# Semaphore rework of the pipelined DLRM/CIN kernel: initial credits for the loop semaphores, one semaphore for both spill streams, and a different gate on the index reload

A Trainium2 kernel in raw Bass, reviewed for correctness before it was run.

## The reference

~~~python
import numpy as np
import jax
import jax.numpy as jnp
def _softmax(x, axis=-1):
    return jax.nn.softmax(x, axis=axis)
def _gelu(x):
    return jax.nn.gelu(x, approximate=True)
def _silu(x):
    return jax.nn.silu(x)
def _sigmoid(x):
    return jax.nn.sigmoid(x)
def _layernorm(x, axis=-1, eps=1e-05):
    m = jnp.mean(x, axis=axis, keepdims=True)
    v = jnp.var(x, axis=axis, keepdims=True)
    return (x - m) / jnp.sqrt(v + eps)
def _scatter_add(tgt, idx, src, axis=0):
    return tgt.at[idx].add(src)
def _segment_sum(src, seg, n):
    return jax.ops.segment_sum(src, seg, n)
kernel_name = 'mk_dlrm_tower_d1_rec_r8_5b49fd'
def setup_inputs(seed: int=0):
    np.random.seed(seed)
    _w = jnp.asarray
    def _rec_inputs():
        import jax
        import jax.numpy as jnp
        _tk = jax.random.key(seed)
        dense_ctx = jax.random.normal(jax.random.fold_in(_tk, 190), (512, 16), jnp.float32)
        ids = jnp.stack([jax.random.randint(jax.random.fold_in(_tk, 200 + f), (512,), 0, v, jnp.int32) for f, v in enumerate([12500, 125000, 1000, 12500, 125000, 1250, 12500, 1250, 12500, 125000, 1250, 1000, 1000, 1000, 12500, 1000, 1250, 1250, 12500, 1250, 12500, 1000, 1250, 1250, 12500, 1000, 1000, 1000, 1250, 1000, 1000, 1000])], axis=1)
        tbl_0 = 0.05 * jax.random.normal(jax.random.fold_in(_tk, 500 + 0), (12500, 64), jnp.float32)
        tbl_1 = 0.05 * jax.random.normal(jax.random.fold_in(_tk, 500 + 1), (125000, 64), jnp.float32)
        tbl_2 = 0.05 * jax.random.normal(jax.random.fold_in(_tk, 500 + 2), (1000, 64), jnp.float32)
        tbl_3 = 0.05 * jax.random.normal(jax.random.fold_in(_tk, 500 + 3), (12500, 64), jnp.float32)
        tbl_4 = 0.05 * jax.random.normal(jax.random.fold_in(_tk, 500 + 4), (125000, 64), jnp.float32)
        tbl_5 = 0.05 * jax.random.normal(jax.random.fold_in(_tk, 500 + 5), (1250, 64), jnp.float32)
        tbl_6 = 0.05 * jax.random.normal(jax.random.fold_in(_tk, 500 + 6), (12500, 64), jnp.float32)
        tbl_7 = 0.05 * jax.random.normal(jax.random.fold_in(_tk, 500 + 7), (1250, 64), jnp.float32)
        tbl_8 = 0.05 * jax.random.normal(jax.random.fold_in(_tk, 500 + 8), (12500, 64), jnp.float32)
        tbl_9 = 0.05 * jax.random.normal(jax.random.fold_in(_tk, 500 + 9), (125000, 64), jnp.float32)
        tbl_10 = 0.05 * jax.random.normal(jax.random.fold_in(_tk, 500 + 10), (1250, 64), jnp.float32)
        tbl_11 = 0.05 * jax.random.normal(jax.random.fold_in(_tk, 500 + 11), (1000, 64), jnp.float32)
        tbl_12 = 0.05 * jax.random.normal(jax.random.fold_in(_tk, 500 + 12), (1000, 64), jnp.float32)
        tbl_13 = 0.05 * jax.random.normal(jax.random.fold_in(_tk, 500 + 13), (1000, 64), jnp.float32)
        tbl_14 = 0.05 * jax.random.normal(jax.random.fold_in(_tk, 500 + 14), (12500, 64), jnp.float32)
        tbl_15 = 0.05 * jax.random.normal(jax.random.fold_in(_tk, 500 + 15), (1000, 64), jnp.float32)
        tbl_16 = 0.05 * jax.random.normal(jax.random.fold_in(_tk, 500 + 16), (1250, 64), jnp.float32)
        tbl_17 = 0.05 * jax.random.normal(jax.random.fold_in(_tk, 500 + 17), (1250, 64), jnp.float32)
        tbl_18 = 0.05 * jax.random.normal(jax.random.fold_in(_tk, 500 + 18), (12500, 64), jnp.float32)
        tbl_19 = 0.05 * jax.random.normal(jax.random.fold_in(_tk, 500 + 19), (1250, 64), jnp.float32)
        tbl_20 = 0.05 * jax.random.normal(jax.random.fold_in(_tk, 500 + 20), (12500, 64), jnp.float32)
        tbl_21 = 0.05 * jax.random.normal(jax.random.fold_in(_tk, 500 + 21), (1000, 64), jnp.float32)
        tbl_22 = 0.05 * jax.random.normal(jax.random.fold_in(_tk, 500 + 22), (1250, 64), jnp.float32)
        tbl_23 = 0.05 * jax.random.normal(jax.random.fold_in(_tk, 500 + 23), (1250, 64), jnp.float32)
        tbl_24 = 0.05 * jax.random.normal(jax.random.fold_in(_tk, 500 + 24), (12500, 64), jnp.float32)
        tbl_25 = 0.05 * jax.random.normal(jax.random.fold_in(_tk, 500 + 25), (1000, 64), jnp.float32)
        tbl_26 = 0.05 * jax.random.normal(jax.random.fold_in(_tk, 500 + 26), (1000, 64), jnp.float32)
        tbl_27 = 0.05 * jax.random.normal(jax.random.fold_in(_tk, 500 + 27), (1000, 64), jnp.float32)
        tbl_28 = 0.05 * jax.random.normal(jax.random.fold_in(_tk, 500 + 28), (1250, 64), jnp.float32)
        tbl_29 = 0.05 * jax.random.normal(jax.random.fold_in(_tk, 500 + 29), (1000, 64), jnp.float32)
        tbl_30 = 0.05 * jax.random.normal(jax.random.fold_in(_tk, 500 + 30), (1000, 64), jnp.float32)
        tbl_31 = 0.05 * jax.random.normal(jax.random.fold_in(_tk, 500 + 31), (1000, 64), jnp.float32)
        _rk = jax.random.fold_in(_tk, 7)
        W_top1 = 0.0606339 * jax.random.normal(jax.random.fold_in(_tk, 801), (272, 512), jnp.float32)
        W_top2 = 0.0441942 * jax.random.normal(jax.random.fold_in(_tk, 802), (512, 256), jnp.float32)
        W_top3 = 0.0625 * jax.random.normal(jax.random.fold_in(_tk, 803), (256, 1), jnp.float32)
        b_top1 = jnp.zeros((512,), jnp.float32)
        b_top2 = jnp.zeros((256,), jnp.float32)
        return (dense_ctx, ids, tbl_0, tbl_1, tbl_2, tbl_3, tbl_4, tbl_5, tbl_6, tbl_7, tbl_8, tbl_9, tbl_10, tbl_11, tbl_12, tbl_13, tbl_14, tbl_15, tbl_16, tbl_17, tbl_18, tbl_19, tbl_20, tbl_21, tbl_22, tbl_23, tbl_24, tbl_25, tbl_26, tbl_27, tbl_28, tbl_29, tbl_30, tbl_31, W_top1, b_top1, W_top2, b_top2, W_top3)
    dense_ctx, ids, tbl_0, tbl_1, tbl_2, tbl_3, tbl_4, tbl_5, tbl_6, tbl_7, tbl_8, tbl_9, tbl_10, tbl_11, tbl_12, tbl_13, tbl_14, tbl_15, tbl_16, tbl_17, tbl_18, tbl_19, tbl_20, tbl_21, tbl_22, tbl_23, tbl_24, tbl_25, tbl_26, tbl_27, tbl_28, tbl_29, tbl_30, tbl_31, W_top1, b_top1, W_top2, b_top2, W_top3 = _rec_inputs()
    def _L0_rec_setup():
        import jax, jax.numpy as jnp
        import numpy as np
        B, NF, EMB = (256, 32, 64)
        FEAT_MAP_DIM = [128, 128, 128]
        key = jax.random.key(seed)
        ks = jax.random.split(key, 7)
        inp = jax.random.normal(ks[0], (B, NF, EMB), dtype=jnp.float32)
        in_chs = [NF * NF, FEAT_MAP_DIM[0] // 2 * NF, FEAT_MAP_DIM[1] // 2 * NF]
        params = {}
        for i, (ic, oc) in enumerate(zip(in_chs, FEAT_MAP_DIM)):
            bound = 1.0 / np.sqrt(ic)
            params[f'W{i}'] = jax.random.uniform(ks[1 + 2 * i], (oc, ic), jnp.float32, -bound, bound)
            params[f'b{i}'] = jax.random.uniform(ks[2 + 2 * i], (oc,), jnp.float32, -bound, bound)
        return {'inp': inp, **params}
    _L0_rec_all = _L0_rec_setup()
    _L0_rec_in = {k: v for k, v in _L0_rec_all.items() if k in ('W0', 'b0', 'W1', 'b1', 'W2', 'b2')}
    del _L0_rec_all
    return {'dense_ctx': dense_ctx, 'ids': ids, 'tbl_0': tbl_0, 'tbl_1': tbl_1, 'tbl_2': tbl_2, 'tbl_3': tbl_3, 'tbl_4': tbl_4, 'tbl_5': tbl_5, 'tbl_6': tbl_6, 'tbl_7': tbl_7, 'tbl_8': tbl_8, 'tbl_9': tbl_9, 'tbl_10': tbl_10, 'tbl_11': tbl_11, 'tbl_12': tbl_12, 'tbl_13': tbl_13, 'tbl_14': tbl_14, 'tbl_15': tbl_15, 'tbl_16': tbl_16, 'tbl_17': tbl_17, 'tbl_18': tbl_18, 'tbl_19': tbl_19, 'tbl_20': tbl_20, 'tbl_21': tbl_21, 'tbl_22': tbl_22, 'tbl_23': tbl_23, 'tbl_24': tbl_24, 'tbl_25': tbl_25, 'tbl_26': tbl_26, 'tbl_27': tbl_27, 'tbl_28': tbl_28, 'tbl_29': tbl_29, 'tbl_30': tbl_30, 'tbl_31': tbl_31, 'W_top1': W_top1, 'b_top1': b_top1, 'W_top2': W_top2, 'b_top2': b_top2, 'W_top3': W_top3, 'L0_rec_W0': _L0_rec_in['W0'], 'L0_rec_b0': _L0_rec_in['b0'], 'L0_rec_W1': _L0_rec_in['W1'], 'L0_rec_b1': _L0_rec_in['b1'], 'L0_rec_W2': _L0_rec_in['W2'], 'L0_rec_b2': _L0_rec_in['b2']}
def reference(dense_ctx, ids, tbl_0, tbl_1, tbl_2, tbl_3, tbl_4, tbl_5, tbl_6, tbl_7, tbl_8, tbl_9, tbl_10, tbl_11, tbl_12, tbl_13, tbl_14, tbl_15, tbl_16, tbl_17, tbl_18, tbl_19, tbl_20, tbl_21, tbl_22, tbl_23, tbl_24, tbl_25, tbl_26, tbl_27, tbl_28, tbl_29, tbl_30, tbl_31, W_top1, b_top1, W_top2, b_top2, W_top3, L0_rec_W0, L0_rec_b0, L0_rec_W1, L0_rec_b1, L0_rec_W2, L0_rec_b2):
    import jax
    import jax.numpy as jnp
    def _L0_rec_ref(inp, W0, b0, W1, b1, W2, b2):
        import jax, jax.numpy as jnp
        import numpy as np
        B, NF, EMB = (256, 32, 64)
        FEAT_MAP_DIM = [128, 128, 128]
        nf = inp.shape[1]
        Ws, bs = ([W0, W1, W2], [b0, b1, b2])
        h = inp
        outs = []
        n_layers = len(Ws)
        for i, (W, b) in enumerate(zip(Ws, bs)):
            O, Hj = (W.shape[0], h.shape[1])
            Wr = W.reshape(O, Hj, nf)
            nxt = jnp.einsum('bjk,bzk,ojz->bok', h, inp, Wr) + b[None, :, None]
            if i != n_layers - 1:
                h, o = (nxt[:, :O // 2], nxt[:, O // 2:])
            else:
                o = nxt
            outs.append(o)
        out = jnp.concatenate(outs, axis=1)
        return jnp.sum(out, axis=2)
    e = jnp.stack([tbl_0[ids[:, 0]], tbl_1[ids[:, 1]], tbl_2[ids[:, 2]], tbl_3[ids[:, 3]], tbl_4[ids[:, 4]], tbl_5[ids[:, 5]], tbl_6[ids[:, 6]], tbl_7[ids[:, 7]], tbl_8[ids[:, 8]], tbl_9[ids[:, 9]], tbl_10[ids[:, 10]], tbl_11[ids[:, 11]], tbl_12[ids[:, 12]], tbl_13[ids[:, 13]], tbl_14[ids[:, 14]], tbl_15[ids[:, 15]], tbl_16[ids[:, 16]], tbl_17[ids[:, 17]], tbl_18[ids[:, 18]], tbl_19[ids[:, 19]], tbl_20[ids[:, 20]], tbl_21[ids[:, 21]], tbl_22[ids[:, 22]], tbl_23[ids[:, 23]], tbl_24[ids[:, 24]], tbl_25[ids[:, 25]], tbl_26[ids[:, 26]], tbl_27[ids[:, 27]], tbl_28[ids[:, 28]], tbl_29[ids[:, 29]], tbl_30[ids[:, 30]], tbl_31[ids[:, 31]]], axis=1)
    z = _L0_rec_ref(e, L0_rec_W0, L0_rec_b0, L0_rec_W1, L0_rec_b1, L0_rec_W2, L0_rec_b2)
    z = z.reshape(z.shape[0], -1)
    h = jnp.concatenate([z, dense_ctx], axis=1)
    h = jnp.maximum(h @ W_top1 + b_top1, 0.0)
    h = jnp.maximum(h @ W_top2 + b_top2, 0.0)
    y = h @ W_top3
    return y
_drawn_inputs = setup_inputs
def setup_inputs(seed=0):
    import zlib
    import numpy as np
    out = dict(_drawn_inputs(seed))
    spreads = {'b_top1': (0.0, 0.509), 'b_top2': (0.0, 0.1)}
    factors = {'tbl_0': 8.0,
     'tbl_1': 8.0,
     'tbl_2': 8.0,
     'tbl_3': 8.0,
     'tbl_4': 8.0,
     'tbl_5': 8.0,
     'tbl_6': 8.0,
     'tbl_7': 8.0,
     'tbl_8': 8.0,
     'tbl_9': 8.0,
     'tbl_10': 8.0,
     'tbl_11': 8.0,
     'tbl_12': 8.0,
     'tbl_13': 8.0,
     'tbl_14': 8.0,
     'tbl_15': 8.0,
     'tbl_16': 8.0,
     'tbl_17': 8.0,
     'tbl_18': 8.0,
     'tbl_19': 8.0,
     'tbl_20': 8.0,
     'tbl_21': 8.0,
     'tbl_22': 8.0,
     'tbl_23': 8.0,
     'tbl_24': 8.0,
     'tbl_25': 8.0,
     'tbl_26': 8.0,
     'tbl_27': 8.0,
     'tbl_28': 8.0,
     'tbl_29': 8.0,
     'tbl_30': 8.0,
     'tbl_31': 8.0,
     'L0_rec_W0': 3.111,
     'L0_rec_W1': 8.0,
     'L0_rec_W2': 8.0}
    for name, (base, spread) in spreads.items():
        noise = np.random.default_rng([zlib.crc32(name.encode()), seed]).standard_normal(out[name].shape)
        drawn = base * np.exp(spread * noise) if base else spread * noise
        out[name] = jnp.asarray(drawn.astype(out[name].dtype))
    for name, factor in factors.items():
        out[name] = (out[name] * factor).astype(out[name].dtype)
    return out
~~~

## The kernel before

This version passed the check below.

~~~python
from contextlib import ExitStack
import concourse.bass as bass
from concourse import mybir
FP32 = mybir.dt.float32
INT32 = mybir.dt.int32
ALU = mybir.AluOpType
ACT = mybir.ActivationFunctionType
B, NF, K = 512, 32, 64
C = 64
P = 128
DENSE = 16
GROUPS = B // P
TILES = 16
STEPS = B // 2 // TILES
QUARTERS = 4
FQ = NF // QUARTERS
PAIRS = NF * (NF + 1) // 2
COLS = PAIRS + NF
HALFCOLS = COLS // 2
CHUNKS = [(c, min(P, PAIRS - c)) for c in range(0, PAIRS, P)]
NCH = len(CHUNKS)
LOT = 4
BANK = 512
G1COLS, G0COLS = TILES * NF, 2 * (TILES // 4) * NF
KEEP = G1COLS + G0COLS
SLOTS = 4
FIRST_LOOKUPS = STEPS - QUARTERS
def pair_at(z):
    return 32 * z if z < 16 else 33 * (31 - z) + 1
def g2_segments():
    out = []
    for z in range(NF):
        low = min(z, 16)
        if low:
            out.append((z, pair_at(0) + z, 32, 0, low))
        if z > 16:
            out.append((z, pair_at(16) + z, -33, 16, z - 16))
        out.append((z, pair_at(z) + z, 1, z, NF - z))
    return out
def dlrm_tower(nc, dense_ctx, ids, tables, W_top1, b_top1, W_top2, b_top2, W_top3,
               W0, b0, W1, b1, W2, b2, y_out):
    ctx = ExitStack()
    with ctx:
        def sb(name, shape, dt=FP32):
            return ctx.enter_context(nc.sbuf_tensor(name, shape, dt))
        def ps(name, shape):
            return ctx.enter_context(nc.psum_tensor(name, shape, FP32))
        def sem(name):
            return ctx.enter_context(nc.semaphore(name))
        XCOLS, PCOLS = GROUPS * NF * K, TILES * COLS
        xp = sb("xp", [P, XCOLS + PCOLS])
        XT = xp[:, 0:XCOLS].rearrange("p (g z s) -> p g z s", g=GROUPS, z=NF)
        PX = xp[:, XCOLS:XCOLS + PCOLS].rearrange("p (t c) -> p t c", t=TILES)
        T_flat = sb("T_sb", [P, TILES * COLS])
        T_sb = T_flat[:, :].rearrange("p (t c) -> p t c", t=TILES)
        PT = sb("PT", [P, SLOTS, BANK])
        E_q = sb("E_q", [P, FQ, K])
        H_sb = sb("H_sb", [P, 2, BANK])
        H_bd = sb("H_bd", [P, TILES, P])
        W1_bd = sb("W1_bd", [P, NF, P])
        b1_bd = sb("b1_bd", [P, P])
        W0T = sb("W0T", [P, NCH, C])
        G2_flat = sb("G2_sb", [P, NF * B // 2])
        G2_sb = G2_flat[:, :].rearrange("p (y s) -> p y s", y=NF)
        kept = sb("kept", [P, KEEP])
        ident = sb("ident", [P, P])
        ids_0 = sb("ids_0", [P, NF], INT32)
        ids_g = sb("ids_g", [P, NF], INT32)
        Wt1 = sb("Wt1", [P, 2, 512])
        Wt1d = sb("Wt1d", [DENSE, 512])
        Wt2 = sb("Wt2", [P, 4, 256])
        Wt3 = sb("Wt3", [P, 2])
        dT = sb("dT", [DENSE, B])
        b0_col = sb("b0_col", [P, 1])
        zb = sb("zb", [P, 2])
        zb64 = sb("zb64", [P, 2])
        bt1 = sb("bt1", [P, 4])
        bt2 = sb("bt2", [P, 2])
        raw = XCOLS
        W0_raw = xp[:, raw:raw + 1024].rearrange("p (i z) -> p i z", z=NF)
        W1_raw = xp[:, raw + 1024:raw + 3072].rearrange("p (i z) -> p i z", z=NF)
        W2_raw = xp[:, raw + 3072:raw + 5120].rearrange("p (i z) -> p i z", z=NF)
        W0_sym = xp[0:C, raw + 5120:raw + 5120 + PAIRS]
        d_raw = xp[:, raw + 5888:raw + 5888 + GROUPS * DENSE].rearrange("p (g d) -> p g d", g=GROUPS)
        E_0 = G2_flat[:, 0:NF * K].rearrange("p (z k) -> p z k", z=NF)
        W2T_new = T_flat[:, 0:4096].rearrange("p (y o) -> p y o", y=NF)
        W0z_new = T_flat[:, 4096:6144].rearrange("p (y o) -> p y o", y=NF)
        W1h_new = T_flat[:, 6144:8192].rearrange("p (z o) -> p z o", z=NF)
        W2T = xp[:, 0:4096].rearrange("p (y o) -> p y o", y=NF)
        G01 = xp[:, 4096:4096 + STEPS * KEEP].rearrange("p (n c) -> p n c", n=STEPS)
        G1_all = G01[:, :, 0:G1COLS].rearrange("p n (z t) -> p n z t", z=NF)
        G0_all = G01[:, :, G1COLS:KEEP].rearrange("p n (h y q) -> p n h y q", h=2, y=NF)
        W0z = PT[:, :, :].rearrange("p a b -> p (a b)").rearrange("p (y o) -> p y o", y=NF)
        W1h = H_bd[:, :, :].rearrange("p a b -> p (a b)").rearrange("p (z o) -> p z o", z=NF)
        zA = T_flat[:, 0:512]
        zB = T_flat[:, 512:1024]
        h1 = T_flat[:, 1024:3072].rearrange("p (m b) -> p m b", m=4)
        h2 = T_flat[:, 3072:4096].rearrange("p (m b) -> p m b", m=2)
        y_sb = T_flat[0:1, 4096:4608]
        weights_out = nc.dram_tensor("weights_out", [P, 8192], FP32, kind="Internal").ap()
        kept_out = nc.dram_tensor("kept_out", [STEPS, P, KEEP], FP32, kind="Internal").ap()
        psT = ps("psT", [P, 4, BANK])
        psP = ps("psP", [P, 2, BANK])
        psH = ps("psH", [P, BANK])
        psG = ps("psG", [P, BANK])
        small_in = sem("small_in")
        w0_in, w1_in, w2_in = sem("w0_in"), sem("w1_in"), sem("w2_in")
        ids0_in, idsg_in = sem("ids0_in"), sem("idsg_in")
        zeroed = sem("zeroed")
        w0_sym = sem("w0_sym")
        zb_ready = sem("zb_ready")
        w_tr = sem("w_tr")
        w_evac = sem("w_evac")
        w_spilled = sem("w_spilled")
        first_rows = [sem(f"first_rows{q}") for q in range(QUARTERS)]
        rows_in = sem("rows_in")
        lookups_begun = sem("lookups_begun")
        x_tr = sem("x_tr")
        x_evac = sem("x_evac")
        px_ready = sem("px_ready")
        p_tr = sem("p_tr")
        p_evac = sem("p_evac")
        p_used = sem("p_used")
        h_evac = sem("h_evac")
        h_tr = sem("h_tr")
        hbd_ready = sem("hbd_ready")
        t_ready = sem("t_ready")
        t_evac = sem("t_evac")
        g0_ready = sem("g0_ready")
        g0_evac = sem("g0_evac")
        g1_kept = sem("g1_kept")
        kept_sent = sem("kept_sent")
        g2_ready = sem("g2_ready")
        g2_evac = sem("g2_evac")
        w2t_in, w0z_in, w1h_in, g01_in = sem("w2t_in"), sem("w0z_in"), sem("w1h_in"), sem("g01_in")
        z0_ready, z1_ready, z2_ready = sem("z0_ready"), sem("z1_ready"), sem("z2_ready")
        z_evac = sem("z_evac")
        h1_ready, h1_evac = sem("h1_ready"), sem("h1_evac")
        h2_ready, h2_evac = sem("h2_ready"), sem("h2_evac")
        y_ready, y_evac, y_sent = sem("y_ready"), sem("y_evac"), sem("y_sent")
        LOTS = 2 * 2 * NCH
        N_ZERO = 3
        W_BANKS = NF // 4 + NF // 8 + NF // 4 + 2
        SMALL = 13
        block = ctx.enter_context(nc.Block())
        @block.sync
        def _(sp):
            sp.dma_start(ids_0[:, :], ids[0:P, :]).then_inc(ids0_in, 16)
            sp.dma_start(W0_raw.rearrange("p i z -> p (i z)"), W0).then_inc(w0_in, 16)
            sp.dma_start(W1_raw.rearrange("p i z -> p (i z)"), W1).then_inc(w1_in, 16)
            sp.dma_start(W2_raw.rearrange("p i z -> p (i z)"), W2).then_inc(w2_in, 16)
            sp.dma_start(d_raw, dense_ctx.rearrange("(g p) d -> p g d", p=P)).then_inc(w2_in, 16)
            sp.dma_start(Wt1[:, :, :], W_top1[0:2 * P, :].rearrange("(a p) n -> p a n", p=P)).then_inc(small_in, 16)
            sp.dma_start(Wt1d[:, :], W_top1[2 * P:2 * P + DENSE, :]).then_inc(small_in, 16)
            sp.dma_start(Wt2[:, :, :], W_top2.rearrange("(a p) n -> p a n", p=P)).then_inc(small_in, 16)
            sp.dma_start(Wt3[:, :], W_top3.rearrange("(a p) o -> p (a o)", p=P),
                         allow_slow_non_contiguous=True).then_inc(small_in, 16)
            sp.dma_start(bt1[:, :], b_top1.rearrange("(m p) -> p m", p=P),
                         allow_slow_non_contiguous=True).then_inc(small_in, 16)
            sp.dma_start(bt2[:, :], b_top2.rearrange("(m p) -> p m", p=P),
                         allow_slow_non_contiguous=True).then_inc(small_in, 16)
            for lot in range(2):
                sp.dma_start(b0_col[C * lot:C * lot + C, :], b0[0:C].unsqueeze(1)).then_inc(small_in, 16)
            sp.dma_start(zb[0:C, 0:1], b0[C:P].unsqueeze(1)).then_inc(small_in, 16)
            sp.dma_start(zb[C:P, 0:1], b1[C:P].unsqueeze(1)).then_inc(small_in, 16)
            sp.dma_start(zb[:, 1:2], b2.unsqueeze(1)).then_inc(small_in, 16)
            sp.wait_ge(zeroed, N_ZERO)
            for h in range(2):
                sp.dma_start(b1_bd[C * h:C * h + C, C * h:C * h + C],
                             b1[0:C].unsqueeze(0).broadcast_to([C, C])).then_inc(small_in, 16)
            sp.wait_ge(w_evac, W_BANKS)
            sp.dma_start(weights_out, T_flat[:, 0:8192]).then_inc(w_spilled, 16)
            with sp.Fori(0, STEPS) as n:
                sp.wait_ge(g1_kept, n + 1)
                sp.wait_ge(g0_evac, n + 1)
                sp.dma_start(kept_out[bass.ds(n, 1), :, :].rearrange("a p c -> (a p) c"), kept[:, :])\
                  .then_inc(kept_sent, 16)
            sp.wait_ge(w_spilled, 16)
            sp.wait_ge(p_used, LOTS // 2 * STEPS)
            sp.dma_start(W0z.rearrange("p y o -> p (y o)"), weights_out[:, 4096:6144]).then_inc(w0z_in, 16)
            sp.wait_ge(px_ready, STEPS)
            sp.dma_start(W2T.rearrange("p y o -> p (y o)"), weights_out[:, 0:4096]).then_inc(w2t_in, 16)
            sp.wait_ge(g0_ready, STEPS)
            sp.dma_start(W1h.rearrange("p z o -> p (z o)"), weights_out[:, 6144:8192]).then_inc(w1h_in, 16)
            sp.wait_ge(kept_sent, 16 * STEPS)
            sp.dma_start(G01, kept_out.rearrange("n p c -> p n c")).then_inc(g01_in, 16)
            sp.wait_ge(y_evac, 1)
            sp.dma_start(y_out.rearrange("(g h s) o -> o h g s", g=GROUPS, h=2),
                         y_sb.rearrange("o (h g s) -> o h g s", h=2, g=GROUPS)).then_inc(y_sent, 16)
            sp.wait_ge(y_sent, 16)
        @block.gpsimd
        def _(pool):
            nc.gpsimd.memset(ident[:, :], 0.0).then_inc(zeroed, 1)
            nc.gpsimd.memset(b1_bd[:, :], 0.0).then_inc(zeroed, 1)
            nc.gpsimd.memset(H_bd[:, :, :], 0.0).then_inc(zeroed, 1)
            pool.wait_ge(zeroed, N_ZERO)
            nc.gpsimd.affine_select(out=ident[:, :], in_=ident[:, :], compare_op=ALU.not_equal, fill=1.0,
                                    base=0, pattern=[[-1, P]], channel_multiplier=1).then_inc(zeroed, 1)
            pool.wait_ge(ids0_in, 16)
            for z in range(NF):
                nc.gpsimd.indirect_dma_start(
                    out=E_0[:, z, :], out_offset=None, in_=tables[z],
                    in_offset=bass.IndirectOffsetOnAxis(ap=ids_0[:, z:z + 1], axis=0),
                ).then_inc(first_rows[z // FQ], 16)
            with pool.Fori(1, GROUPS) as g:
                pool.wait_ge(rows_in, 16 * NF * (g - 1))
                pool.dma_start(ids_g[:, :], ids[bass.ds(g * P, P), :]).then_inc(idsg_in, 16)
                pool.wait_ge(idsg_in, 16 * g)
                for q in range(QUARTERS):
                    pool.wait_ge(x_tr, QUARTERS * g + q)
                    pool.sem_inc(lookups_begun, 1)
                    for z in range(FQ * q, FQ * q + FQ):
                        nc.gpsimd.indirect_dma_start(
                            out=E_q[:, z - FQ * q, :], out_offset=None, in_=tables[z],
                            in_offset=bass.IndirectOffsetOnAxis(ap=ids_g[:, z:z + 1], axis=0),
                        ).then_inc(rows_in, 16)
        @block.tensor
        def _(pe):
            mm = nc.tensor.matmul
            def transposed_to(out, rows, first, eye):
                n = rows.shape[1]
                return mm(out[first:first + n], rows, eye, start=True, stop=True, tile_position=(0, first))
            def x_transposes(rows, bank):
                for a in range(FQ):
                    for h in range(2):
                        last = transposed_to(psP[:, bank, K * a:K * a + K], rows[:, a, :], C * h,
                                             ident[:, C * h:C * h + C])
                last.then_inc(x_tr, 1)
            def lot_transposes(m, pr, c, lot):
                k = (pr * NCH + c) * 2 + lot
                c0, cn = CHUNKS[c]
                if k >= 2:
                    pe.wait_ge(p_evac, LOTS * m + k - 1)
                for a in range(LOT):
                    tile = (2 * pr + lot) * LOT + a
                    last = nc.tensor.transpose(psP[0:cn, k % 2, P * a:P * a + P],
                                               PX[:, tile, c0:c0 + cn], ident[:, :])
                last.then_inc(p_tr, 1)
            def h_matmuls(m, pr, c):
                cn = CHUNKS[c][1]
                k = (pr * NCH + c) * 2
                pe.wait_ge(p_evac, LOTS * m + k + 2)
                for lot in range(2):
                    last = mm(psH[C * lot:C * lot + C, :], W0T[0:cn, c, :], PT[0:cn, (k + lot) % SLOTS, :],
                              start=(c == 0), stop=(c == NCH - 1), tile_position=(0, C * lot))
                last.then_inc(p_used, 1)
            def h_transposes(m, pr):
                pe.wait_ge(h_evac, 2 * m + pr + 1)
                for a in range(LOT):
                    last = nc.tensor.transpose(psT[:, pr, P * a:P * a + P], H_sb[:, pr, P * a:P * a + P],
                                               ident[:, :])
                last.then_inc(h_tr, 1)
            def next_h(m, g2):
                for pr in range(2):
                    for c in range(NCH):
                        for lot in range(2):
                            lot_transposes(m, pr, c, lot)
                        if c == 0 and pr == 1:
                            h_matmuls(m, 0, NCH - 1)
                            g2(2)
                            h_transposes(m, 0)
                        if c == 1 and pr == 1:
                            h_matmuls(m, 1, 0)
                        elif c:
                            h_matmuls(m, pr, c - 1)
                        g2(5)
                h_matmuls(m, 1, NCH - 1)
                g2(3)
                h_transposes(m, 1)
            count = [0]
            def next_bank():
                k = count[0]
                count[0] += 1
                if k >= 4:
                    pe.wait_ge(w_evac, k - 3)
                return psT[:, k % 4, :]
            pe.wait_ge(zeroed, N_ZERO + 1)
            pe.wait_ge(w1_in, 16)
            for z in range(0, NF, 4):
                bank = next_bank()
                for a in range(4):
                    for h in range(2):
                        last = transposed_to(bank[:, P * a:P * a + P], W1_raw[:, 0:C, z + a], C * h, ident[:, :])
                last.then_inc(w_tr, 1)
            pe.wait_ge(w0_in, 16)
            for y in range(0, NF, 8):
                bank = next_bank()
                for a in range(8):
                    for j in range(4):
                        last = transposed_to(bank[:, C * a:C * a + C], W0_raw[:, :, y + a], NF * j, ident[:, C:P])
                last.then_inc(w_tr, 1)
            pe.wait_ge(w2_in, 32)
            for y in range(0, NF, 4):
                bank = next_bank()
                for a in range(4):
                    for h in range(2):
                        last = transposed_to(bank[:, P * a:P * a + P], W2_raw[:, 0:C, y + a], C * h, ident[:, :])
                last.then_inc(w_tr, 1)
            bank = next_bank()
            for g in range(GROUPS):
                last = nc.tensor.transpose(bank[0:DENSE, P * g:P * g + P], d_raw[:, g, :], ident[:, :])
            last.then_inc(w_tr, 1)
            pe.wait_ge(w0_sym, 3)
            bank = next_bank()
            for c, (c0, cn) in enumerate(CHUNKS):
                last = nc.tensor.transpose(bank[0:cn, C * c:C * c + C], W0_sym[:, c0:c0 + cn], ident[0:C, 0:C])
            last.then_inc(w_tr, 1)
            for q in range(QUARTERS):
                pe.wait_ge(first_rows[q], 16 * FQ)
                if q >= 2:
                    pe.wait_ge(x_evac, q - 1)
                x_transposes(E_0[:, FQ * q:FQ * q + FQ, :], q % 2)
            pe.wait_ge(w_evac, W_BANKS)
            pe.wait_ge(px_ready, 1)
            next_h(0, lambda count: None)
            pe.wait_ge(small_in, 16 * (SMALL))
            def step(n, lookups, last_step):
                if lookups:
                    pe.wait_ge(rows_in, 16 * FQ * (n + 1))
                    pe.wait_ge(p_evac, LOTS * (n + 1))
                    x_transposes(E_q, 1)
                pe.wait_ge(hbd_ready, 4 * (n + 1))
                pe.wait_ge(g0_evac, n)
                for t in range(TILES):
                    if t >= 2:
                        pe.wait_ge(t_evac, TILES * n + t - 1)
                    for a in range(2):
                        last = mm(psT[:, 2 * (t % 2) + a, 0:HALFCOLS], H_bd[:, t, :],
                                  PX[:, t, HALFCOLS * a:HALFCOLS * (a + 1)], start=True, stop=True)
                    last.then_inc(t_ready, 1)
                segments = g2_segments()
                done = [0]
                G = psG[:, :].rearrange("p (t y) -> p t y", y=NF)
                def g2(count):
                    for z, col, by, y, cnt in segments[done[0]:done[0] + count]:
                        end = col + by * cnt if by > 0 else col + by * (cnt - 1) - 1
                        last = mm(G[:, :, y:y + cnt], W1_bd[:, z, :], T_sb[:, :, col:min(end, COLS):by],
                                  start=False, stop=(done[0] == len(segments) - 1))
                        done[0] += 1
                        if done[0] == len(segments):
                            last.then_inc(g2_ready, 1)
                pe.wait_ge(g2_evac, n)
                mm(psG[:, :], b1_bd[:, :], PX[:, :, PAIRS:COLS], start=True, stop=False)
                pe.wait_ge(t_evac, TILES * (n + 1))
                g2(1)
                for t in range(TILES):
                    for h in range(2):
                        x = PX[C * h:C * h + C, t, PAIRS:COLS]
                        j, q = t % 4, t // 4
                        last = mm(psT[NF * j:NF * j + NF, 2 + h, NF * q:NF * q + NF], x, x,
                                  start=True, stop=True, tile_position=(C * h, NF * j))
                last.then_inc(g0_ready, 1)
                g2(26)
                if not last_step:
                    pe.wait_ge(px_ready, n + 2)
                    if lookups:
                        pe.wait_ge(x_evac, QUARTERS + n + 1)
                    next_h(n + 1, g2)
                g2(len(segments))
            with pe.Fori(0, FIRST_LOOKUPS) as n:
                step(n, True, False)
            with pe.Fori(FIRST_LOOKUPS, STEPS - 1) as n:
                step(n, False, False)
            step(STEPS - 1, False, True)
            pe.wait_ge(w0z_in, 16)
            pe.wait_ge(w1h_in, 16)
            pe.wait_ge(g01_in, 16)
            pe.wait_ge(t_evac, TILES * STEPS)
            for z in range(NF):
                for h in range(2):
                    for j in (2 * h, 2 * h + 1):
                        r = slice(NF * j, NF * j + NF)
                        last0 = mm(psT[0:C, j, 0:P].rearrange("p (h n q) -> p n h q", h=2, n=STEPS),
                                   W0z[r, z, :], G0_all[r, :, :, z, :],
                                   start=(z == 0), stop=(z == NF - 1), tile_position=(NF * j, 0))
                    r = slice(C * h, C * h + C)
                    last1 = mm(psP[C:P, h, 0:256].rearrange("p (n t) -> p n t", n=STEPS),
                               W1h[r, z, :], G1_all[r, :, z, :],
                               start=(z == 0), stop=(z == NF - 1), tile_position=(C * h, C))
            last0.then_inc(z0_ready, 1)
            last1.then_inc(z1_ready, 1)
            pe.wait_ge(w2t_in, 16)
            pe.wait_ge(g2_evac, STEPS)
            for y in range(NF):
                for h in range(2):
                    r = slice(C * h, C * h + C)
                    last = mm((psH, psG)[h][:, 0:256], W2T[r, y, :], G2_sb[r, y, :],
                              start=(y == 0), stop=(y == NF - 1), tile_position=(C * h, 0))
            last.then_inc(z2_ready, 1)
            pe.wait_ge(z_evac, 8)
            for m in range(4):
                cols = slice(P * m, P * m + P)
                mm(psT[:, m, :], Wt1[:, 0, cols], zA, start=True, stop=False)
                mm(psT[:, m, :], Wt1[:, 1, cols], zB, start=False, stop=False)
                mm(psT[:, m, :], Wt1d[:, cols], dT[:, :], start=False, stop=True).then_inc(h1_ready, 1)
            for a in range(4):
                pe.wait_ge(h1_evac, a + 1)
                for m in range(2):
                    last = mm(psP[:, m, :], Wt2[:, a, P * m:P * m + P], h1[:, a, :],
                              start=(a == 0), stop=(a == 3))
            last.then_inc(h2_ready, 1)
            pe.wait_ge(h2_evac, 2)
            for a in range(2):
                last = mm(psH[0:1, :], Wt3[:, a:a + 1], h2[:, a, :], start=(a == 0), stop=(a == 1))
            last.then_inc(y_ready, 1)
        @block.scalar
        def _(act):
            copy = nc.scalar.copy
            act.wait_ge(zeroed, N_ZERO)
            act.wait_ge(w0_sym, 1)
            k = 0
            for z in range(0, NF, 4):
                bank = psT[:, k % 4, :].rearrange("p (a o) -> p a o", a=4)
                act.wait_ge(w_tr, k + 1)
                for h in range(2):
                    copy(W1_bd[C * h:C * h + C, z:z + 4, C * h:C * h + C], bank[C * h:C * h + C, :, 0:C])
                copy(W1h_new[:, z:z + 4, :], bank[:, :, C:P]).then_inc(w_evac, 1)
                k += 1
            for y in range(0, NF, 8):
                act.wait_ge(w_tr, k + 1)
                copy(W0z_new[:, y:y + 8, :], psT[:, k % 4, :].rearrange("p (a o) -> p a o", a=8))\
                    .then_inc(w_evac, 1)
                k += 1
            for y in range(0, NF, 4):
                act.wait_ge(w_tr, k + 1)
                copy(W2T_new[:, y:y + 4, :], psT[:, k % 4, :].rearrange("p (a o) -> p a o", a=4))\
                    .then_inc(w_evac, 1)
                k += 1
            act.wait_ge(w_tr, k + 1)
            copy(dT[:, :].rearrange("d (h g s) -> d g h s", h=2, g=GROUPS),
                 psT[0:DENSE, k % 4, :].rearrange("d (g h s) -> d g h s", g=GROUPS, h=2)).then_inc(w_evac, 1)
            k += 1
            act.wait_ge(w_tr, k + 1)
            copy(W0T[:, 0:NCH - 1, :], psT[:, k % 4, 0:C * (NCH - 1)].rearrange("p (c i) -> p c i", i=C))
            cn = CHUNKS[-1][1]
            copy(W0T[0:cn, NCH - 1, :], psT[0:cn, k % 4, C * (NCH - 1):C * NCH]).then_inc(w_evac, 1)
            act.wait_ge(small_in, 16 * (SMALL))
            def lot_copies(m, pr, c):
                cn = CHUNKS[c][1]
                for lot in range(2):
                    k = (pr * NCH + c) * 2 + lot
                    act.wait_ge(p_tr, LOTS * m + k + 1)
                    if not (isinstance(m, int) and m == 0 and k < SLOTS):
                        act.wait_ge(p_used, LOTS // 2 * m + k // 2 - 1)
                    copy(PT[0:cn, k % SLOTS, :], psP[0:cn, k % 2, :]).then_inc(p_evac, 1)
            def h_copy(m, pr):
                act.wait_ge(p_used, LOTS // 2 * m + NCH * (pr + 1))
                nc.scalar.activation(H_sb[:, pr, :], psH[:, :], ACT.Identity, bias=b0_col[:, :])\
                    .then_inc(h_evac, 1)
            def h_blocks(m, pr):
                act.wait_ge(h_tr, 2 * m + pr + 1)
                for h in range(2):
                    r = slice(C * h, C * h + C)
                    out = H_bd[r, 2 * LOT * pr:2 * LOT * (pr + 1), C * h:C * h + C]
                    copy(out.rearrange("p (l a) i -> p l a i", l=2),
                         psT[r, pr, :].rearrange("p (a l i) -> p l a i", l=2, i=C)).then_inc(hbd_ready, 1)
            def next_h(m):
                for pr in range(2):
                    for c in range(NCH):
                        lot_copies(m, pr, c)
                        if c == 0 and pr == 1:
                            h_copy(m, 0)
                            h_blocks(m, 0)
                h_copy(m, 1)
                h_blocks(m, 1)
            next_h(0)
            act.wait_ge(w_spilled, 16)
            def step(n, last_step):
                act.wait_ge(g2_ready, n)
                act.wait_ge(g1_kept, n)
                for t in range(TILES):
                    act.wait_ge(t_ready, TILES * n + t + 1)
                    copy(T_sb[:, t, :].rearrange("p (a c) -> p a c", a=2),
                         psT[:, 2 * (t % 2):2 * (t % 2) + 2, 0:HALFCOLS]).then_inc(t_evac, 1)
                if not last_step:
                    next_h(n + 1)
                act.wait_ge(g2_ready, n + 1)
                copy(G2_sb[:, :, bass.ds(n * TILES, TILES)],
                     psG[:, :].rearrange("p (t y) -> p y t", y=NF)).then_inc(g2_evac, 1)
            with act.Fori(0, STEPS - 1) as n:
                step(n, False)
            step(STEPS - 1, True)
            act.wait_ge(zb_ready, 1)
            act.wait_ge(z0_ready, 1)
            for j in range(4):
                nc.scalar.activation(zA[0:C, j:B:4], psT[0:C, j, 0:P], ACT.Identity,
                                     bias=zb64[0:C, 0:1]).then_inc(z_evac, 1)
            act.wait_ge(z1_ready, 1)
            for h in range(2):
                nc.scalar.activation(zA[C:P, 256 * h:256 * h + 256], psP[C:P, h, 0:256], ACT.Identity,
                                     bias=zb64[C:P, 0:1]).then_inc(z_evac, 1)
            act.wait_ge(z2_ready, 1)
            for h in range(2):
                nc.scalar.activation(zB[:, 256 * h:256 * h + 256], (psH, psG)[h][:, 0:256], ACT.Identity,
                                     bias=zb64[:, 1:2]).then_inc(z_evac, 1)
            for m in range(4):
                act.wait_ge(h1_ready, m + 1)
                nc.scalar.activation(h1[:, m, :], psT[:, m, :], ACT.Relu, bias=bt1[:, m:m + 1])\
                    .then_inc(h1_evac, 1)
            act.wait_ge(h2_ready, 1)
            for m in range(2):
                nc.scalar.activation(h2[:, m, :], psP[:, m, :], ACT.Relu, bias=bt2[:, m:m + 1])\
                    .then_inc(h2_evac, 1)
            act.wait_ge(y_ready, 1)
            copy(y_sb, psH[0:1, :]).then_inc(y_evac, 1)
        @block.vector
        def _(dve):
            tt = nc.vector.tensor_tensor
            nc.vector.memset(W1_bd[:, :, :], 0.0).then_inc(w0_sym, 1)
            dve.wait_ge(w0_in, 16)
            for z in range(NF - 1):
                at = pair_at(z)
                tt(W0_sym[:, at + z + 1:at + NF], W0_raw[0:C, z, z + 1:NF], W0_raw[0:C, z + 1:NF, z], ALU.add)
            flat = W0_raw[0:C, :, :].rearrange("p i z -> p (i z)")
            nc.vector.tensor_copy(W0_sym[:, 0:33 * 15 + 1:33], flat[:, 0:33 * 15 + 1:33]).then_inc(w0_sym, 1)
            last_at = pair_at(31) + 31
            nc.vector.tensor_copy(W0_sym[:, last_at:last_at + 32 * 15 + 1:32],
                                  flat[:, 33 * 31:33 * 15:-33]).then_inc(w0_sym, 1)
            dve.wait_ge(small_in, 16 * (SMALL))
            nc.vector.tensor_scalar_mul(zb64[:, :], zb[:, :], float(K)).then_inc(zb_ready, 1)
            def x_copy(bank, out):
                nc.vector.tensor_copy(out, psP[:, bank, :].rearrange("p (a s) -> p a s", a=FQ)).then_inc(x_evac, 1)
            def products(xt):
                for z in range(NF):
                    at = pair_at(z)
                    tt(PX[:, :, at + z:at + NF], xt(z, NF).rearrange("p z s -> p s z"),
                       xt(z, z + 1).rearrange("p z s -> p s z").broadcast_to([P, TILES, NF - z]), ALU.mult)
                nc.vector.tensor_copy(PX[:, :, PAIRS:COLS], xt(0, NF).rearrange("p z s -> p s z"))\
                    .then_inc(px_ready, 1)
            for q in range(QUARTERS):
                dve.wait_ge(x_tr, q + 1)
                x_copy(q % 2, XT[:, 0, FQ * q:FQ * q + FQ, :])
            dve.wait_ge(x_evac, QUARTERS)
            dve.wait_ge(w_tr, W_BANKS)
            products(lambda a, b: XT[:, 0, a:b, 0:TILES])
            X_rows = xp[:, 0:XCOLS].rearrange("p (u s) -> p u s", s=K)
            def keep(n):
                dve.wait_ge(t_evac, TILES * (n + 1))
                dve.wait_ge(kept_sent, 16 * n)
                nc.vector.tensor_copy(kept[:, 0:G1COLS].rearrange("p (z t) -> p t z", z=NF),
                                      T_sb[:, :, PAIRS:COLS]).then_inc(g1_kept, 1)
                for h in range(2):
                    c0 = G1COLS + h * G0COLS // 2
                    last = nc.vector.tensor_copy(
                        kept[:, c0:c0 + G0COLS // 2].rearrange("p (y q) -> p q y", y=NF),
                        psT[:, 2 + h, 0:G0COLS // 2].rearrange("p (q y) -> p q y", y=NF))
                last.then_inc(g0_evac, 1)
            def step(g, q, n, lookups):
                if lookups:
                    dve.wait_ge(x_tr, QUARTERS + n + 1)
                    x_copy(1, X_rows[:, bass.ds((g + 1) * NF + q * FQ, FQ), :])
                    dve.wait_ge(x_evac, QUARTERS + n + 1)
                dve.wait_ge(g0_ready, n + 1)
                if q < QUARTERS - 1:
                    products(lambda a, b: X_rows[:, bass.ds(g * NF + a, b - a), TILES * (q + 1):TILES * (q + 2)])
                else:
                    products(lambda a, b: X_rows[:, bass.ds((g + 1) * NF + a, b - a), 0:TILES])
                keep(n)
            with dve.Fori(0, GROUPS - 1) as g:
                for q in range(QUARTERS):
                    step(g, q, QUARTERS * g + q, True)
            for q in range(QUARTERS - 1):
                step(GROUPS - 1, q, QUARTERS * (GROUPS - 1) + q, False)
            dve.wait_ge(g0_ready, STEPS)
            keep(STEPS - 1)
_TABLES = [f"tbl_{f}" for f in range(NF)]
_INS = ["dense_ctx", "ids", *_TABLES, "W_top1", "b_top1", "W_top2", "b_top2", "W_top3",
        "L0_rec_W0", "L0_rec_b0", "L0_rec_W1", "L0_rec_b1", "L0_rec_W2", "L0_rec_b2"]
def kernel(**inputs):
    import numpy as _np
    import concourse.bacc as _bacc
    from concourse import mybir as _mybir
    from concourse.bass_utils import run_bass_kernel_spmd as _run
    nc = _bacc.Bacc("TRN2", target_bir_lowering=False, num_devices=1)
    arrays, aps = {}, {}
    for name in _INS:
        a = _np.ascontiguousarray(inputs[name])
        arrays[f"in_{name}"] = a
        aps[name] = nc.dram_tensor(f"in_{name}", a.shape, _mybir.dt.from_np(a.dtype), kind="ExternalInput").ap()
    y = nc.dram_tensor("y", [B, 1], _mybir.dt.float32, kind="ExternalOutput").ap()
    dlrm_tower(nc, aps["dense_ctx"], aps["ids"], [aps[t] for t in _TABLES],
               aps["W_top1"], aps["b_top1"], aps["W_top2"], aps["b_top2"], aps["W_top3"],
               aps["L0_rec_W0"], aps["L0_rec_b0"], aps["L0_rec_W1"], aps["L0_rec_b1"],
               aps["L0_rec_W2"], aps["L0_rec_b2"], y)
    r = _run(nc, [arrays], core_ids=[0])
    return r.results[0]["y"]
~~~

## The change

The change makes every loop-carried wait start from a positive count. Each producing engine gives one initial credit with `sem_inc`, and the matching waits move up by one, so step 0 waits on a real increment and no longer on zero. The weight spill and the per-step `kept` spill now share `kept_sent`, which removes `w_spilled`. The Pool engine reloads `ids_g` once PE has transposed the previous group's rows, so it no longer counts `rows_in` itself.

~~~diff
--- before.py
+++ after.py
@@ -110,9 +110,8 @@
         w0_sym = sem("w0_sym")
         zb_ready = sem("zb_ready")
         w_tr = sem("w_tr")
         w_evac = sem("w_evac")
-        w_spilled = sem("w_spilled")
         first_rows = [sem(f"first_rows{q}") for q in range(QUARTERS)]
         rows_in = sem("rows_in")
         lookups_begun = sem("lookups_begun")
         x_tr = sem("x_tr")
@@ -168,22 +167,22 @@
             for h in range(2):
                 sp.dma_start(b1_bd[C * h:C * h + C, C * h:C * h + C],
                              b1[0:C].unsqueeze(0).broadcast_to([C, C])).then_inc(small_in, 16)
             sp.wait_ge(w_evac, W_BANKS)
-            sp.dma_start(weights_out, T_flat[:, 0:8192]).then_inc(w_spilled, 16)
+            sp.dma_start(weights_out, T_flat[:, 0:8192]).then_inc(kept_sent, 16)
             with sp.Fori(0, STEPS) as n:
-                sp.wait_ge(g1_kept, n + 1)
-                sp.wait_ge(g0_evac, n + 1)
+                sp.wait_ge(g1_kept, n + 2)
+                sp.wait_ge(g0_evac, n + 2)
                 sp.dma_start(kept_out[bass.ds(n, 1), :, :].rearrange("a p c -> (a p) c"), kept[:, :])\
                   .then_inc(kept_sent, 16)
-            sp.wait_ge(w_spilled, 16)
+            sp.wait_ge(kept_sent, 16)
             sp.wait_ge(p_used, LOTS // 2 * STEPS)
             sp.dma_start(W0z.rearrange("p y o -> p (y o)"), weights_out[:, 4096:6144]).then_inc(w0z_in, 16)
             sp.wait_ge(px_ready, STEPS)
             sp.dma_start(W2T.rearrange("p y o -> p (y o)"), weights_out[:, 0:4096]).then_inc(w2t_in, 16)
             sp.wait_ge(g0_ready, STEPS)
             sp.dma_start(W1h.rearrange("p z o -> p (z o)"), weights_out[:, 6144:8192]).then_inc(w1h_in, 16)
-            sp.wait_ge(kept_sent, 16 * STEPS)
+            sp.wait_ge(kept_sent, 16 * (STEPS + 1))
             sp.dma_start(G01, kept_out.rearrange("n p c -> p n c")).then_inc(g01_in, 16)
             sp.wait_ge(y_evac, 1)
             sp.dma_start(y_out.rearrange("(g h s) o -> o h g s", g=GROUPS, h=2),
                          y_sb.rearrange("o (h g s) -> o h g s", h=2, g=GROUPS)).then_inc(y_sent, 16)
@@ -202,9 +201,9 @@
                     out=E_0[:, z, :], out_offset=None, in_=tables[z],
                     in_offset=bass.IndirectOffsetOnAxis(ap=ids_0[:, z:z + 1], axis=0),
                 ).then_inc(first_rows[z // FQ], 16)
             with pool.Fori(1, GROUPS) as g:
-                pool.wait_ge(rows_in, 16 * NF * (g - 1))
+                pool.wait_ge(x_tr, QUARTERS * g)
                 pool.dma_start(ids_g[:, :], ids[bass.ds(g * P, P), :]).then_inc(idsg_in, 16)
                 pool.wait_ge(idsg_in, 16 * g)
                 for q in range(QUARTERS):
                     pool.wait_ge(x_tr, QUARTERS * g + q)
@@ -313,15 +312,16 @@
             pe.wait_ge(w_evac, W_BANKS)
             pe.wait_ge(px_ready, 1)
             next_h(0, lambda count: None)
             pe.wait_ge(small_in, 16 * (SMALL))
+            pe.sem_inc(g2_ready, 1)
             def step(n, lookups, last_step):
                 if lookups:
                     pe.wait_ge(rows_in, 16 * FQ * (n + 1))
                     pe.wait_ge(p_evac, LOTS * (n + 1))
                     x_transposes(E_q, 1)
                 pe.wait_ge(hbd_ready, 4 * (n + 1))
-                pe.wait_ge(g0_evac, n)
+                pe.wait_ge(g0_evac, n + 1)
                 for t in range(TILES):
                     if t >= 2:
                         pe.wait_ge(t_evac, TILES * n + t - 1)
                     for a in range(2):
@@ -338,9 +338,9 @@
                                   start=False, stop=(done[0] == len(segments) - 1))
                         done[0] += 1
                         if done[0] == len(segments):
                             last.then_inc(g2_ready, 1)
-                pe.wait_ge(g2_evac, n)
+                pe.wait_ge(g2_evac, n + 1)
                 mm(psG[:, :], b1_bd[:, :], PX[:, :, PAIRS:COLS], start=True, stop=False)
                 pe.wait_ge(t_evac, TILES * (n + 1))
                 g2(1)
                 for t in range(TILES):
@@ -379,9 +379,9 @@
                                start=(z == 0), stop=(z == NF - 1), tile_position=(C * h, C))
             last0.then_inc(z0_ready, 1)
             last1.then_inc(z1_ready, 1)
             pe.wait_ge(w2t_in, 16)
-            pe.wait_ge(g2_evac, STEPS)
+            pe.wait_ge(g2_evac, STEPS + 1)
             for y in range(NF):
                 for h in range(2):
                     r = slice(C * h, C * h + C)
                     last = mm((psH, psG)[h][:, 0:256], W2T[r, y, :], G2_sb[r, y, :],
@@ -463,19 +463,20 @@
                             h_blocks(m, 0)
                 h_copy(m, 1)
                 h_blocks(m, 1)
             next_h(0)
-            act.wait_ge(w_spilled, 16)
+            act.wait_ge(kept_sent, 16)
+            act.sem_inc(g2_evac, 1)
             def step(n, last_step):
-                act.wait_ge(g2_ready, n)
-                act.wait_ge(g1_kept, n)
+                act.wait_ge(g2_ready, n + 1)
+                act.wait_ge(g1_kept, n + 1)
                 for t in range(TILES):
                     act.wait_ge(t_ready, TILES * n + t + 1)
                     copy(T_sb[:, t, :].rearrange("p (a c) -> p a c", a=2),
                          psT[:, 2 * (t % 2):2 * (t % 2) + 2, 0:HALFCOLS]).then_inc(t_evac, 1)
                 if not last_step:
                     next_h(n + 1)
-                act.wait_ge(g2_ready, n + 1)
+                act.wait_ge(g2_ready, n + 2)
                 copy(G2_sb[:, :, bass.ds(n * TILES, TILES)],
                      psG[:, :].rearrange("p (t y) -> p y t", y=NF)).then_inc(g2_evac, 1)
             with act.Fori(0, STEPS - 1) as n:
                 step(n, False)
@@ -530,14 +531,16 @@
             for q in range(QUARTERS):
                 dve.wait_ge(x_tr, q + 1)
                 x_copy(q % 2, XT[:, 0, FQ * q:FQ * q + FQ, :])
             dve.wait_ge(x_evac, QUARTERS)
+            dve.sem_inc(g0_evac, 1)
+            dve.sem_inc(g1_kept, 1)
             dve.wait_ge(w_tr, W_BANKS)
             products(lambda a, b: XT[:, 0, a:b, 0:TILES])
             X_rows = xp[:, 0:XCOLS].rearrange("p (u s) -> p u s", s=K)
             def keep(n):
                 dve.wait_ge(t_evac, TILES * (n + 1))
-                dve.wait_ge(kept_sent, 16 * n)
+                dve.wait_ge(kept_sent, 16 * (n + 1))
                 nc.vector.tensor_copy(kept[:, 0:G1COLS].rearrange("p (z t) -> p t z", z=NF),
                                       T_sb[:, :, PAIRS:COLS]).then_inc(g1_kept, 1)
                 for h in range(2):
                     c0 = G1COLS + h * G0COLS // 2
~~~

## The check

The check is the build for the chip, then a run in the instruction-level simulator with its race detector on. The run must end, and the outputs must be finite and agree with the reference within bounds. The ways it can end:

A. it passes
B. a data race: two accesses to the same memory (SBUF, PSUM or DRAM) that nothing orders, a PSUM bank conflict among them
C. a semaphore race: a wait that different increments can meet, or an increment or clear that is not ordered with a wait and can change what the wait sees
D. deadlock or hang: instructions wait on each other for ever, whether the build finds the cycle, the simulator stops, or the run times out
E. NaN or inf turns up in an output or on the way
F. wrong values: finite, but they differ from the reference by more than the check allows
G. a read of memory that was never written or still holds another tile's data, or an access out of bounds
H. the build refuses the kernel: no space, an operand or instruction that the hardware rules do not allow, or a check of the builder such as low-precision accumulation
I. the chip stops the program with an error

## The review, before the run

The arithmetic and tile contents do not change, so the risk lies in counts, in orderings that are now transitive, and in the shared DMA semaphore.

**g0_evac and g1_kept.** DVE gives one credit each, then `keep(n)` adds one each over 16 steps, for a total of 17. SP waits `n + 2`, which reaches 17 at n = 15. PE waits `g0_evac` at `n + 1` before it reuses psT banks 2 and 3, which means n evacuations. ACT waits `g1_kept` at `n + 1` before it overwrites `T_sb`. `keep(0)` cannot supply the credit that step 0 needs, because it waits for `t_evac` 16, which lies behind both of those waits.

**g2_ready and g2_evac.** PE credits `g2_ready` before step 0, and ACT waits `n + 1` and later `n + 2`. ACT credits `g2_evac` after its `kept_sent` wait, PE waits `n + 1`, and the final wait is `STEPS + 1` = 17 = 1 + 16. PE's first real `g2_ready` needs step 0's `t_evac`, and ACT's first real `g2_evac` needs `g2_ready` 2, so neither credit can be confused with later work.

**The credits themselves.** A sequencer increment does not by itself prove that earlier engine work has completed. Nothing depends on that here: the old step-0 waits were for zero, and no buffer is handed over by the credit. A later increment on the same semaphore comes from a later instruction of the same engine.

**kept_sent.** The weight spill adds 16 and each of the 16 `kept` stores adds 16, for a total of 272 = `16 * (STEPS + 1)`.
- DVE's `kept_sent >= 16 * (n + 1)` covers the spill plus stores 0 to n-1, which is everything issued by then. Store n waits for `keep(n)`.
- The spill and store 0 are never in flight together, because `keep(0)` waits for 16 before it releases store 0.
- ACT's `act.wait_ge(kept_sent, 16)` protects `T_flat` from step 0's copies. Store 0 cannot be issued before ACT passes it, since `t_evac` comes after it.
- SP's `sp.wait_ge(kept_sent, 16)` after the loop deserves the least trust, since store 15 may still be incrementing. By then SP has seen `g1_kept` 17, and DVE had seen `kept_sent` 256 before that. The threshold was met long ago by ordered increments, so store 15's partial increments cannot decide it. The Trainium skill's DMA page warns about two in-flight DMAs filling one count, and that situation does not arise here.

**ids_g.** The reload in trip g must follow trip g-1's indirect reads. `pool.wait_ge(x_tr, QUARTERS * g)` for g = 2 needs `x_tr` 8: four initial transposes plus steps 0 to 3. Step 3 waited `rows_in >= 16 * FQ * 4` = 512 = 16 × 32, so all 32 lookups are complete. For g = 3 the numbers are 12 and 1024.

The order now runs lookup, `rows_in`, PE, `x_tr`, Pool. The reuse of `E_q` between quarters already relied on that same chain. For g = 1, `x_tr` 4 comes from `E_0` and needs no reload, so there is no cycle. The q = 0 wait has the same value, so no lookup waits for a higher `x_tr` count than before.

**Deadlock.** The weight spill depends only on `w_evac`. The DVE credits follow the first X copies, the PE credit follows `small_in`, and ACT's credit follows the spill. None of them waits on step 0. SP's loop reaches its last trip with both counts at 17.

**Missed sites.** Every wait on `g0_evac`, `g1_kept`, `g2_ready`, `g2_evac` and `kept_sent` has moved, and no use of `w_spilled` remains.

**Build.** `sem_inc` was already used on Pool, and loop-register expressions such as `TILES * (n + 1)` were already used in waits. Its use on PE, ACT and DVE is new but looks uniform.

**Unchanged and safe.** PSUM bank use, the aliases of `xp`, `T_flat`, `PT` and `H_bd`, the final reloads, first writes and numerics all stay as in the passing version.

Chances: A 87%, B 3%, C 5%, D 2%, E 0.3%, F 0.7%, G 0.5%, H 1%, I 0.5%.

Forecast: A

## The result

The version passed the check.

## Which parts matter

Each of these was run through the same check:

- the change without its part at lines 114 to 178 (from `w_spilled = sem("w_spilled")`) of the kernel before: read memory that it had not written, or went out of bounds ("RuntimeError: Attempt to read data for sbuf tensor kept (id: 16) accessed memory that's uninitialized")
- the change without its part at lines 185 to 206 (from `sp.wait_ge(kept_sent, 16 * STEPS)`) of the kernel before: failed with a data race ("RaceCondition: Single-core race (core 0) / READ(kept_out) without proper synchronization with prior op WRITE(kept_out) that updates kept_sent to 272, but this READ only waited on kept_sent >= 256. Both are SDMA packets (numbered per (queue, engine) ring, over the whole run, in the order their producers registered them): prior is packets on HWDGE queue of SP (qSPDynamicHW) engines 0,1,2,3,4,5,6,7,8,9,10,11,12,13,14,15 (#34 on engine 0); current is packets on HWDGE queue of SP (qSPDynamicHW) engines 0,1,2,3,4,5,6,7,8,9,10,11,12,13,14,15 (#38 on engine 0): ")

## Why

The change raises five counts by one unit (one credit, or one spill of 16) and moves the waits by the same amount. It holds because the moved sites agree with each other and no threshold can be met by the wrong increment.

**SP's loop against the DVE credits.** `dve.sem_inc(g0_evac, 1)` and `dve.sem_inc(g1_kept, 1)` bring both counts to 1 before any `keep`. Trip 0 of SP's loop therefore waits for `n + 2` = 2, which only `keep(0)` can supply. The last trip waits for 17, which is 1 + 16.

The run without lines 114 to 178 decides this place. That part restores `n + 1` in SP's loop, and the spill's own `w_spilled`, while DVE still gives the credits. The first trip then passes on the credit, and the store reads `kept` before `keep(0)` has written it: "Attempt to read data for sbuf tensor kept (id: 16) accessed memory that's uninitialized".

**The final reload of `kept_out`.** The spill adds 16 and sixteen stores add 256, so the last store takes `kept_sent` to 272. `sp.wait_ge(kept_sent, 16 * (STEPS + 1))` asks for exactly that.

The run without lines 185 to 206 restores 256, and the detector reports the unordered pair: the store "that updates kept_sent to 272", and a read that "only waited on kept_sent >= 256". One spill too few in the sum lets the last store escape the wait.

**`kept` as a single buffer.** `dve.wait_ge(kept_sent, 16 * (n + 1))` covers the spill and stores 0 to n-1. Had it stayed at `16 * n`, `keep(1)` would pass on the spill's 16 alone while store 0 might still be reading `kept` (not run).

**Sharing `kept_sent`.** ACT's `act.wait_ge(kept_sent, 16)` stands before its step 0. Store 0 needs `keep(0)`, which needs `t_evac` 16, which needs ACT past that wait. Only the spill can meet it, so `T_flat` is free when ACT starts writing `T_sb`.

SP's wait for 16 after the loop is safe for another reason. Before trip 15 could pass, `keep(15)` had already seen 256. Partial increments of store 15 cannot decide a threshold of 16.

**PSUM hand-overs.**
- `pe.wait_ge(g0_evac, n + 1)` keeps PE from writing psT banks 2 and 3 (tile t = 1) while the previous `keep` still reads them.
- `act.wait_ge(g2_ready, n + 2)` keeps ACT from copying `psG` before its group ends. At `n + 1`, step 0 would pass on PE's credit (not run).

**The credits avoid a cycle.** In code order, PE's wait on `g0_evac` stands before its first T matmul, and the copies in DVE's `keep(0)` come after its wait for `t_evac` 16. Without the credit PE would wait for `keep(0)`, and `keep(0)` would wait for copies of tiles that PE had not produced (not run).

**`ids_g`.** `pool.wait_ge(x_tr, QUARTERS * g)` asks for 8 at g = 2: four first transposes and those of steps 0 to 3. Step 3 had waited for `rows_in` 16 × 8 × 4 = 512, which is all 32 lookups of the previous group. For g = 3 the numbers are 12 and 1024.

**What is not settled.** The second run also restored the old Pool wait, but its race names only `kept_out`. It says nothing for or against the `x_tr` gate, which rests on the passing version and the count above. No run isolates the moves on `g2_ready`, `g2_evac`, or the PE, ACT and DVE sides of `g0_evac`, `g1_kept` and `kept_sent`.

## On a chip

The pass rests on the simulator and its race detector; no chip run is shown. The Trainium skill's DMA page says that a DMA's semaphore rises engine by engine, and that two in-flight DMAs on one semaphore can fill a count early; by the code, the spill and store 0 are never in flight together, and store n waits for `keep(n)`, which waits for every earlier store. The credits come from `sem_inc`, and the skill's PSUM page says a sequencer-only increment is no proof that earlier engine work is complete; the code hands over no buffer on a credit.

## The review in hindsight

The forecast was right. The deciding step was to treat each semaphore as an initial amount plus a sum over the trips, and to compare every wait with it: 17 for `g0_evac` and `g1_kept`, 272 for `kept_sent`, 17 for the last `g2_evac` wait. Both runs with a part left out broke at places it had counted: SP's `n + 2` in the loop, and `16 * (STEPS + 1)` before the reload.

For `kept_sent` it also asked which increments could meet a threshold, as in "Store 0 cannot be issued before ACT passes it, since `t_evac` comes after it". That closed the doubt about two streams on one semaphore.

One sentence leaves out its condition: "A later increment on the same semaphore comes from a later instruction of the same engine." Program order alone is a thin argument where a sequencer increment follows increments on engine completion; here each credit comes before them. The review did not lean on it, because it showed for each credit that the first real increment lies behind a wait that the credit opens.

## What to carry to other kernels

When a semaphore gets an initial credit, or increments from a second stream, recount every wait on it, on every engine, loop trips and final waits alike. A wait left at its old value passes one hand-over early: here that gave a read of unwritten `kept` in the first trip, and a race on `kept_out` at the end. When two DMA streams share a semaphore, show for each threshold that only the intended transfers can have met it, since a partly finished DMA also raises the count.
